# A change to a kernel

A Trainium2 kernel in raw Bass. Each change is traced through the code before it is run; then its result is given, and at the end why.

## The inputs

The reference program's inputs, by name, type and shape:

~~~text
x: float32 [50000, 128]
src: int32 [25000]
dst: int32 [25000]
L0_gnn_W1: float32 [128, 256]
L0_gnn_b1: float32 [256]
L0_gnn_W2: float32 [256, 128]
L0_gnn_b2: float32 [128]
L1_gnn_W_msg: float32 [128, 128]
L1_gnn_b_msg: float32 [128]
L1_gnn_W_att: float32 [256, 1]
L1_gnn_b_att: float32 [1]
L1_gnn_W_ih: float32 [384, 128]
L1_gnn_b_ih: float32 [384]
L1_gnn_W_hh: float32 [384, 128]
L1_gnn_b_hh: float32 [384]
L1_gnn_gamma: float32 [128]
L1_gnn_beta: float32 [128]
~~~

## The kernel

This version passes the check below. Parts that the changes do not touch are left out, as marked.

~~~python
from contextlib import ExitStack
import concourse.bass as bass
import numpy as np
from concourse import mybir
N = 50000
E = 25000
D = 128
P = 128
J = 4
GN = J * P
NG = -(-N // GN)
NP = NG * GN
NT = NG * J
TAIL = N - (NG - 1) * GN
U = 4
KEPT = 54
FREE = NG - KEPT
HS = 7
HU = 2 * HS
ET = -(-E // P)
EP = ET * P
EL = EP + P
QC = 4
QT = NT // QC
DM = D + 2
PAD_DST = 65535
SKIP = 1 << 20
SURE = 1e30
LN_EPS = 1e-5
BN_EPS = 1e-5
ALU = mybir.AluOpType
ACT = mybir.ActivationFunctionType
AX_X = mybir.AxisListType.X
F32 = mybir.dt.float32
I32 = mybir.dt.int32
F16 = mybir.dt.float16
BF16 = mybir.dt.bfloat16
class Group:
    def __init__(self, i, c, kept=None):
        self.i, self.c = i, c
        self.index = i * U + c
        self.fixed = isinstance(i, int)
        self.kept = self.index >= FREE if self.fixed else kept
    def slot(self, k):
        return self.c % k
    def done(self):
        return self.i * U + (self.c + 1)
    def freed(self, k):
        return self.i * U + (self.c + 1 - k)
    def dma(self, k, n=1):
        return self.i * (16 * n * (U // k)) + 16 * n * (self.c // k + 1)
    def dma_freed(self, k, n=1):
        return self.i * (16 * n * (U // k)) + 16 * n * (self.c // k)
def groups_of_slot(u, k):
    return len(range(u, NG, k))
def wait_all_dmas(eng, slots, n=1, groups=NG):
    for u, sem in enumerate(slots):
        eng.wait_ge(sem, 16 * n * len(range(u, groups, len(slots))))
def wait(eng, sem, value):
    if isinstance(value, int) and value <= 0:
        return
    eng.wait_ge(sem, value)
def in_register(eng, value):
    return value if isinstance(value, int) else eng.to_reg(value)
def run_pass(eng, step, lag, kept_only=False):
    def at(i, u, kept=None):
        def group_of(stage_lag):
            g = Group(i, u - stage_lag, kept)
            return None if g.fixed and not (FREE if kept_only else 0) <= g.index < NG else g
        return group_of
    first, border, last = -(-(lag + U) // U), FREE // U, NG // U
    if not kept_only:
        for t in range(first * U):
            step(at(t // U, t % U))
        with eng.Fori(first, border) as i:
            for u in range(U):
                step(at(i, u, False))
    for t in range(border * U, (border + first) * U):
        step(at(t // U, t % U))
    with eng.Fori(border + first, last) as i:
        for u in range(U):
            step(at(i, u, True))
    for t in range(last * U, NG + lag):
        step(at(t // U, t % U))
def build_gnn(nc, x, src, dst, w1, b1, w2, b2, wmsg, bmsg, watt, batt, wih, bih, whh, bhh, gamma, beta, out):
    ctx = ExitStack()
    with ctx:
        def sb(name, shape, dt=F32):
            return ctx.enter_context(nc.sbuf_tensor(name, shape, dt))
        def sem(name):
            return ctx.enter_context(nc.semaphore(name))
        def sems(name, k):
            return [sem(f"{name}{u}") for u in range(k)]
        XP = nc.dram_tensor("XP", [NG, P, J * D], F32).ap()
        G2 = nc.dram_tensor("G2", [NG, P, J * D], F32).ap()
        MT = nc.dram_tensor("MT", [NG, P, J * DM], F32).ap()
        SUM = nc.dram_tensor("SUM", [NG, P, J * D], F32).ap()
        SUMM = nc.dram_tensor("SUMM", [NG, P, J * DM], F32).ap()
        OWN = nc.dram_tensor("OWN", [NG, P, J * D], F32).ap()
        YT = nc.dram_tensor("YT", [NG, P, GN], F32).ap()
        HT = nc.dram_tensor("HT", [NG, P, GN], F32).ap()
        AD = nc.dram_tensor("AD", [NG, P, J], F32).ap()
        xp_rows = XP.rearrange("g p (j d) -> (g p j) d", d=D)
        g2_rows = G2.rearrange("g p (j d) -> (g p j) d", d=D)
        mt_rows = MT.rearrange("g p (j d) -> (g p j) d", d=DM)
        sum_rows = SUM.rearrange("g p (j d) -> (g p j) d", d=D)
        summ_rows = SUMM.rearrange("g p (j d) -> (g p j) d", d=DM)
        def group_of_table(table, g):
            return table[bass.ds(g.index, 1)].rearrange("a p n -> (a p) n")
        bank = [ctx.enter_context(nc.psum_tensor(f"bank{b}", [P, 512], F32)) for b in range(8)]
        bank_r, bank_n = (bank[2], bank[6]), (bank[5], bank[7])
        ident = sb("ident", [P, P])
        ones = sb("ones", [P, P])
        scale_diag = sb("scale_diag", [P, P])
        before = sb("before", [P, P])
        after = sb("after", [P, P])
        col_n = sb("col_n", [P, P])
        part_n = sb("part_n", [P, 1])
        tile_h = sb("tile_h", [P, NT], F16)
        tile_base = sb("tile_base", [P, NT])
        sum_row = sb("sum_row", [P, NT])
        w1_sb = sb("w1_sb", [P, 2 * P])
        w2_sb = sb("w2_sb", [P, 2, D])
        wm_sb = sb("wm_sb", [P, DM])
        wih_sb = sb("wih_sb", [P, 3 * D])
        whh_sb = sb("whh_sb", [P, 3 * D])
        b1_sb = sb("b1_sb", [P, 2])
        bih_sb = sb("bih_sb", [P, 3])
        bhh_sb = sb("bhh_sb", [P, 3])
        brz_sb = sb("brz_sb", [P, 2])
        gb_sb = sb("gb_sb", [P, 2])
        batt_sb = sb("batt_sb", [P, 1])
        b2_row = sb("b2_row", [P, D])
        bm_row = sb("bm_row", [P, DM])
        eps_sb = sb("eps_sb", [P, 2])
        ROWI = sb("ROWI", [P, NT], I32)
        LOC = sb("LOC", [P, NT])
        DINV = sb("DINV", [P, NT])
        slow = sb("slow", [P, 1])
        fast = sb("fast", [P, 1])
        slow_i = sb("slow_i", [P, 1], I32)
        def several(name, n, shape, dt=F32):
            return [sb(f"{name}{u}", shape, dt) for u in range(n)]
        zeros = sb("zeros", [P, J * DM])
        e_src = sb("e_src", [P, ET], I32)
        e_dst = sb("e_dst", [P, ET], I32)
# ... lines 147 to 160 left out
        def two(name, shape, dt=F32):
            return [sb(f"{name}{u}", shape, dt) for u in range(2)]
# ... lines 163 to 165 left out
        loc_g = several("loc_g", 2, [P, J])
        la = several("la", 2, [P, J])
        lg = several("lg", 2, [P, J])
        att = several("att", 2, [P, J])
        ad_out = several("ad_out", 4, [P, J])
        st6 = several("st6", 4, [P, J, 6])
        st_s = several("st_s", 4, [P, J])
        st_d = several("st_d", 4, [P, J])
        st_v = several("st_v", 4, [P, J])
        st_q = several("st_q", 4, [P, J])
        st_r = several("st_r", 4, [P, J])
        st_m = several("st_m", 4, [P, J])
        hsum = sb("hsum", [P, NG])
        hsq = sb("hsq", [P, NG])
        bn = sb("bn", [P, 8])
        gath = several("gath", 4, [P, J, DM])
        onehot = several("onehot", 2, [P, J, P])
        keep = sb("keep", [P, KEPT * GN])
        def kept(g, at=0, n=GN):
            return keep[:, bass.ds((g.index - FREE) * GN + at, n)]
        first_steps = ExitStack()
        def early(name, shape, dt=F32):
            return first_steps.enter_context(nc.sbuf_tensor(name, shape, dt))
        dst_e = early("dst_e", [P, ET], I32)
        src_e = early("src_e", [P, ET], I32)
        hi_i = early("hi_i", [P, ET], I32)
        lo_i = early("lo_i", [P, ET], I32)
        hi_f = early("hi_f", [P, ET])
        lo_f = early("lo_f", [P, ET])
        oh_hi = early("oh_hi", [P, HS, NT], BF16)
        oh_lo = early("oh_lo", [P, HS, P], BF16)
        cnt = early("cnt", [P, NT])
        deg = early("deg", [P, NT])
        root = early("root", [P, NT])
        t_a = early("t_a", [P, NT])
        t_b = early("t_b", [P, NT])
        tile_cnt = early("tile_cnt", [P, QC])
        start_i = early("start_i", [P, QC], I32)
        win_src = early("win_src", [P, QC, P], I32)
        win_dst = early("win_dst", [P, QC, P], I32)
        win_t = early("win_t", [P, QC, P], I32)
        win_u = early("win_u", [P, QC, P], I32)
        win_sf = early("win_sf", [P, QC, P])
        win_df = early("win_df", [P, QC, P])
        held = early("held", [P, 1])
        first_steps.close()
        pages = several("page", 28, [P, J * DM])[::-1]
        def names(*counts):
            left = iter(pages)
            return [[next(left)[:, 0:GN] for _ in range(n)] for n in counts]
        s_x, s_o = names(4, 4)
        a_x, a_xb, a_v, a_s, a_T, a_h0, a_h1, a_g, a_r = names(4, 4, 2, 2, 2, 2, 2, 4, 4)
        n_r, n_z, n_y, n_T = names(4, 4, 4, 4)
        n_m = pages[16:20]
        c_y, c_ad, c_h, c_a, c_r, c_z, c_u, c_n, c_t, c_d, c_e, c_sq, c_junk = names(4, 4, 4, 2, 2, 2, 2, 2, 1, 1, 2, 1, 1)
        o_h, o_y, o_t, o_o = names(4, 4, 4, 4)
        loaded = sem("loaded")
        w_loaded = sem("w_loaded")
        consts = sem("consts")
        zeroed = sem("zeroed")
        oh_ready = sem("oh_ready")
        oh_used = sem("oh_used")
        deg_plus = sem("deg_plus")
        rooted = sem("rooted")
        cnt_copied = sem("cnt_copied")
        tile_cnts = sem("tile_cnts")
        tile_cnts_sb = sem("tile_cnts_sb")
        starts = sem("starts")
        starts_sb = sem("starts_sb")
        windows = sem("windows")
        windows_f = sem("windows_f")
        windows_T = sem("windows_T")
        held_rows = sem("held_rows")
# ... lines 239 to 242 left out
        def gathered(n, g):
            return g.dma(4, J) + 16 * J * n * groups_of_slot(g.slot(4), 4)
# ... lines 245 to 261 left out
        W_LOADS = 15
        CONSTS = 9
        CLEARS = 1
        def general_clear(sp, n, table, width):
            flag = sp.value_load(slow_i[0:1, 0:1], min_val=0, max_val=1)
            with sp.If(flag > 0):
                with sp.Fori(0, NG) as g:
                    sp.dma_start(table[bass.ds(g, 1)].rearrange("a p n -> (a p) n"), zeros[:, 0:J * width])\
                      .then_inc(gen["clear"], 16)
        def general_pool(pool, n, rows, sums, width):
            q = gen
            flag = pool.value_load(slow_i[0:1, 0:1], min_val=0, max_val=1)
            with pool.If(flag > 0):
                pool.wait_ge(q["clear"], 16 * NG * (n + 1))
                last_row = pool.to_reg(NP - 1)
                with pool.Fori(0, ET) as t:
                    tiles = in_register(pool, t + (n * ET + 1))
                    pool.wait_ge(ready, 1)
                    pool.wait_ge(q["idx"], tiles)
                    pool.indirect_dma_start(e_msg[:, 0:width], None, rows, bass.IndirectOffsetOnAxis(ap=one_src[:, 0:1], axis=0),
                                            bounds_check=last_row, oob_is_err=False).then_inc(q["rows"], 16)
                    pool.indirect_dma_start(e_sum[:, 0:width], None, sums, bass.IndirectOffsetOnAxis(ap=one_tab[:, 0:1], axis=0),
                                            bounds_check=last_row, oob_is_err=False).then_inc(q["rows2"], 16)
                    if n == 2:
                        pool.indirect_dma_start(e_tgt[:, 0:width], None, rows, bass.IndirectOffsetOnAxis(ap=one_tab[:, 0:1], axis=0),
                                                bounds_check=last_row, oob_is_err=False).then_inc(q["attd"], 16)
                    pool.wait_ge(ready, 1)
                    pool.wait_ge(q["new"], tiles)
                    pool.indirect_dma_start(sums, bass.IndirectOffsetOnAxis(ap=one_out[:, 0:1], axis=0), e_new[:, 0:width], None,
                                            bounds_check=last_row, oob_is_err=False).then_inc(q["out"], 16)
                pool.wait_ge(q["out"], 16 * ET * (n + 1))
        def general_act(act, n):
            flag = act.value_load(slow_i[0:1, 0:1], min_val=0, max_val=1)
            with act.If(flag > 0):
                q = gen
                with act.Fori(0, ET) as t:
                    act.wait_ge(q["msg"], t + 1)
                    nc.scalar.activation(e_att[:, 1:2], e_att[:, 0:1], ACT.Sigmoid, bias=batt_sb[:, 0:1]).then_inc(q["att"], 1)
        def general_tensor(pe, n, width):
            flag = pe.value_load(slow_i[0:1, 0:1], min_val=0, max_val=1)
            q = gen
            with pe.If(flag > 0):
                with pe.Fori(0, ET) as t:
                    pe.wait_ge(q["idx"], t + (n * ET + 1))
                    nc.tensor.transpose(bank[5][:, 0:P], e_col[:], ident[:]).then_inc(q["colT"], 1)
                    pe.wait_ge(q["same"], t + (n * ET + 1))
                    nc.tensor.matmul(bank[6][:, 0:width], e_same[:], e_msg[:, 0:width], start=True, stop=True).then_inc(q["prod"], 1)
        def general_vector(dve, n, width, link):
            flag = dve.value_load(slow_i[0:1, 0:1], min_val=0, max_val=1)
            q = gen
            with dve.If(flag > 0):
                with dve.Fori(0, ET) as t:
                    nc.vector.tensor_copy(one_src[:], e_src[:, bass.ds(t, 1)])
                    nc.vector.tensor_copy(one_tab[:], e_dst[:, bass.ds(t, 1)])
                    nc.vector.tensor_copy(one_f[:, 0:1], e_dstf[:, bass.ds(t, 1)])
                    nc.vector.tensor_scalar(e_col[:], ones[:], e_dstf[:, bass.ds(t, 1)], None, ALU.mult).then_inc(q["idx"], 1)
                    dve.wait_ge(q["colT"], t + (n * ET + 1))
                    dve.wait_ge(q["idx"], t + (n * ET + 1))
                    nc.vector.tensor_scalar(e_same[:], bank[5][:, 0:P], one_f[:, 0:1], None, ALU.is_equal).then_inc(q["place"], 1)
                    dve.wait_ge(q["place"], t * 3 + (3 * n * ET + 1))
                    nc.vector.tensor_tensor_reduce(e_junk[:], e_same[:], after[:], 1.0, 0.0, ALU.mult, ALU.add, one_f[:, 1:2])\
# ... lines 323 to 328 left out
                    if n == 2:
# ... lines 330 to 332 left out
                        dve.wait_ge(q["att"], t + 1)
                        nc.vector.tensor_scalar(e_msg[:, 0:width], e_msg[:, 0:width], e_att[:, 1:2], None, ALU.mult).then_inc(q["same"], 1)
                    else:
                        dve.wait_ge(q["place"], t * 3 + (3 * n * ET + 3))
# ... lines 337 to 346 left out
        def _(sp):
# ... lines 348 to 361 left out
            with sp.Fori(0, KEPT) as i:
                sp.dma_start(keep[:, bass.ds(i * GN, GN)], x[bass.ds(i + FREE, 1)].rearrange("a p n -> (a p) n")).then_inc(kept_in, 16)
            def scale(group_of):
                if (g := group_of(0)) and not g.kept:
                    k = g.slot(4)
                    wait(sp, s_done, g.freed(4))
                    sp.dma_start(s_x[k], group_of_table(x, g)).then_inc(s_in[k], 16)
                if g := group_of(3):
                    k = g.slot(4)
                    done, half = in_register(sp, g.done()), in_register(sp, g.done() - FREE)
                    wait(sp, s_done, done)
                    if g.kept:
                        wait(sp, s_half, half)
                    sp.dma_start(group_of_table(XP, g), s_o[k]).then_inc(s_st[k], 16)
# ... lines 376 to 379 left out
            def conv(group_of):
                if (g := group_of(0)) and not g.kept:
                    k = g.slot(4)
                    wait(sp, a_xbs, g.freed(4))
                    sp.dma_start(a_x[k], group_of_table(x, g)).then_inc(a_in[k], 16)
                if g := group_of(6):
                    k = g.slot(4)
                    wait(sp, a_gs, g.done())
                    sp.dma_start(group_of_table(G2, g), a_g[k]).then_inc(a_st[k], 16)
                    wait(sp, a_rs, g.done())
                    sp.dma_start(group_of_table(OWN, g), a_r[k]).then_inc(a_st[k], 16)
# ... lines 391 to 409 left out
            def gru(group_of):
                if g := group_of(0):
                    k = g.slot(4)
                    wait(sp, c_las, g.freed(4))
                    sp.dma_start(c_ad[k], AD[bass.ds(g.index, 1)].rearrange("a p j -> a (p j)").to_broadcast([P, GN]))\
                      .then_inc(c_ina[k], 16)
                if g := group_of(2):
# ... lines 417 to 419 left out
                    sp.dma_start(c_y[k], group_of_table(YT, g)).then_inc(c_iny[k], 16)
                if (g := group_of(7)) and not g.kept:
                    k = g.slot(4)
                    wait(sp, c_hh, g.done())
                    sp.dma_start(group_of_table(HT, g), c_h[k]).then_inc(c_st[k], 16)
            run_pass(sp, gru, 7)
            wait_all_dmas(sp, c_st, 1, FREE)
            sp.wait_ge(c_sqs, NG)
            def final(group_of):
                if g := group_of(0):
                    k = g.slot(4)
                    if not g.kept:
                        wait(sp, o_tr, g.freed(4))
                        sp.dma_start(o_h[k], group_of_table(HT, g)).then_inc(o_inh[k], 16)
                    wait(sp, o_q, g.freed(4))
                    if g.kept:
                        wait(sp, o_tr, g.freed(4))
                    sp.dma_start(o_y[k], group_of_table(YT, g)).then_inc(o_iny[k], 16)
                if g := group_of(7):
                    k = g.slot(4)
                    wait(sp, o_oo, g.done())
                    sp.dma_start(group_of_table(out, g), o_o[k]).then_inc(o_st[k], 16)
            run_pass(sp, final, 7)
            wait_all_dmas(sp, o_st)
        @block.gpsimd
        def _(pool):
            exact = dict(allow_small_or_imprecise_dtypes=True)
            nc.gpsimd.iota(tile_h[:], [[1, NT]], base=0, channel_multiplier=0, **exact).then_inc(consts, 1)
            nc.gpsimd.iota(col_n[:], [[1, P]], base=0, channel_multiplier=0, **exact).then_inc(consts, 1)
            nc.gpsimd.iota(part_n[:], [[0, 1]], base=0, channel_multiplier=1, **exact).then_inc(consts, 1)
            nc.gpsimd.iota(tile_base[:], [[P, NT]], base=0, channel_multiplier=0, **exact).then_inc(consts, 1)
            nc.gpsimd.iota(sum_row[:], [[GN, NG], [1, J]], base=0, channel_multiplier=J, **exact).then_inc(consts, 1)
            nc.gpsimd.memset(ones[:], 1.0).then_inc(consts, 1)
            pool.wait_ge(consts, 6)
            for m, op, base, step in ((ident, ALU.is_equal, 0, -1), (before, ALU.is_gt, 0, 1)):
                nc.gpsimd.affine_select(out=m[:], in_=ones[:], compare_op=op, fill=0.0, base=base,
                                        pattern=[[step, P]], channel_multiplier=-step).then_inc(consts, 1)
            nc.gpsimd.affine_select(out=after[:], in_=ones[:], compare_op=ALU.is_gt, fill=0.0, base=0,
                                    pattern=[[-1, P]], channel_multiplier=1).then_inc(consts, 1)
            pool.wait_ge(starts_sb, 1)
            for arr, win in ((src, win_src), (dst, win_dst)):
                flat = arr.rearrange("(a b) -> a b", b=1)
                for c in range(QC):
                    nc.gpsimd.indirect_dma_start(win[0:QT, c, :], None, flat,
                                                 bass.IndirectOffsetOnAxis(ap=start_i[0:QT, c:c + 1], axis=0)).then_inc(windows, 16)
            def gathers(n, table, sum_table, width, used_rows):
                last_row = pool.to_reg(NP - 1)
                def step(group_of, rows):
                    g = group_of(0)
                    k = g.slot(4)
                    pair = rowi[k // 2]
                    copied = in_register(pool, g.i * (U // 2) + (g.c // 2 + 1) + n * (NG // 2))
                    used = in_register(pool, g.freed(4))
                    if k % 2 == 0:
                        reads = in_register(pool, gathered(n, g) - 16 * J)
# ... lines 475 to 477 left out
                        wait(pool, landed[k + 1], reads2)
                        nc.gpsimd.tensor_copy(pair[:], ROWI[:, bass.ds(g.index * J, 2 * J)]).then_inc(idx, 1)
                    pool.wait_ge(ready, 1)
                    if k % 2 == 0:
                        wait(pool, idx, copied)
                    wait(pool, used_rows, used)
                    for j in range(J):
                        nc.gpsimd.indirect_dma_start(gath[k][:, j, 0:width], None, rows,
                                                     bass.IndirectOffsetOnAxis(ap=pair[:, k % 2 * J + j:k % 2 * J + j + 1], axis=0),
                                                     bounds_check=last_row, oob_is_err=False).then_inc(landed[k], 16)
                flag = pool.value_load(slow_i[0:1, 0:1], min_val=0, max_val=1)
                with pool.If(flag < 1):
                    run_pass(pool, lambda group_of: step(group_of, table), 0)
                with pool.If(flag > 0):
                    run_pass(pool, lambda group_of: step(group_of, sum_table), 0)
                for u in range(4):
# ... lines 494 to 507 left out
        def _(act):
# ... lines 509 to 513 left out
            def scale(group_of):
                if g := group_of(0):
                    k = g.slot(4)
                    wait(act, s_done, g.freed(4))
                    if g.kept:
                        wait(act, s_half, g.freed(4) - FREE)
                    nc.scalar.activation(scl[k][:], DINV[:, bass.ds(g.index * J, J)], ACT.Copy).then_inc(s_dd, 1)
                    if not g.kept:
                        wait(act, s_in[k], g.dma(4))
# ... lines 523 to 579 left out
            def gru(group_of):
# ... lines 581 to 613 left out
                if g := group_of(5):
                    k = g.slot(4)
                    wait(act, c_hh, g.done())
                    wait(act, c_sqs, g.done() - 1)
                    n = TAIL if g.fixed and g.index == NG - 1 else GN
                    nc.scalar.activation(c_sq[0][:, 0:n], kept(g, 0, n) if g.kept else c_h[k], ACT.Square,
                                         accum_out=hsq[:, bass.ds(g.index, 1)]).then_inc(c_sqs, 1)
            act.wait_ge(bn_ok, 1)
            run_pass(act, gru, 5)
# ... lines 623 to 626 left out
            def final(group_of):
                if g := group_of(3):
                    k = g.slot(4)
                    wait(act, o_var, g.done())
                    nc.scalar.activation(st_q[k][:], st_v[k][:], ACT.Sqrt, bias=eps_sb[:, 0:1], scale=1.0 / D).then_inc(o_root, 1)
                if g := group_of(4):
                    k = g.slot(4)
                    wait(act, o_rs, g.done())
                    wait(act, o_st[k], g.dma_freed(4))
                    for j in range(J):
                        last = nc.scalar.activation(o_o[k][:, j * D:(j + 1) * D], bank[k][:, j * D:(j + 1) * D], ACT.Identity,
                                                    bias=st_m[k][:, j:j + 1], scale=st_r[k][:, j:j + 1])
                    last.then_inc(o_oo, 1)
            run_pass(act, final, 4)
        @block.vector
        def _(dve):
            count = [0]
            def link(ins):
                count[0] += 1
                ins.then_inc(dchain, 1)
                dve.wait_ge(dchain, count[0])
            nc.vector.memset(bm_row[:, D:DM], 0.0).then_inc(zeroed, 1)
            nc.vector.memset(eps_sb[:, 0:1], LN_EPS)
            link(nc.vector.memset(eps_sb[:, 1:2], BN_EPS))
            dve.wait_ge(loaded, 32)
            nc.vector.tensor_scalar(hi_i[:], dst_e[:], 7, None, ALU.logical_shift_right)
            link(nc.vector.tensor_scalar(lo_i[:], dst_e[:], P - 1, None, ALU.bitwise_and))
            nc.vector.tensor_copy(hi_f[:], hi_i[:])
            link(nc.vector.tensor_copy(lo_f[:], lo_i[:]))
            dve.wait_ge(consts, CONSTS)
            def one_hots(i):
                for c in range(HU):
                    if c % 2 == 0:
                        wait(dve, oh_used, i * HU + (c + 2 - HS))
                    s = c % HS
                    nc.vector.tensor_scalar(oh_hi[:, s, :], tile_h[:], hi_f[:, bass.ds(i * HU + c, 1)], None, ALU.is_equal)
                    nc.vector.tensor_scalar(oh_lo[:, s, :], tile_h[:, 0:P], lo_f[:, bass.ds(i * HU + c, 1)], None, ALU.is_equal)\
                      .then_inc(oh_ready, 1)
            one_hots(0)
            with dve.Fori(1, ET // HU) as i:
                one_hots(i)
            dve.wait_ge(oh_used, ET)
            nc.vector.tensor_scalar(deg[:], bank[0][:, 0:NT], 1.0, None, ALU.add).then_inc(deg_plus, 1)
            nc.vector.tensor_copy(cnt[:], bank[0][:, 0:NT]).then_inc(cnt_copied, 1)
            dve.wait_ge(rooted, 1)
            dve.wait_ge(deg_plus, 1)
            link(nc.vector.reciprocal(DINV[:], root[:]))
            link(nc.vector.tensor_tensor(t_a[:], DINV[:], DINV[:], ALU.mult))
            link(nc.vector.tensor_tensor(t_b[:], t_a[:], deg[:], ALU.mult))
            link(nc.vector.tensor_scalar(t_a[:], t_b[:], -0.5, 1.5, ALU.mult, ALU.add))
            nc.vector.tensor_tensor(DINV[:], DINV[:], t_a[:], ALU.mult).then_inc(dinv_ready, 1)
            dve.wait_ge(tile_cnts, 1)
            nc.vector.tensor_copy(tile_cnt[0:QT, :], bank[1][0:QT, 0:QC]).then_inc(tile_cnts_sb, 1)
            dve.wait_ge(starts, 1)
            nc.vector.tensor_copy(start_i[0:QT, :], bank[2][0:QT, 0:QC]).then_inc(starts_sb, 1)
            dve.wait_ge(windows, 16 * 2 * QC)
            q = slice(0, QT)
            def table_row(to, of, tmp):
                link(nc.vector.tensor_scalar(to, of, P - 1, 2, ALU.bitwise_and, ALU.logical_shift_left))
                link(nc.vector.tensor_scalar(tmp, of, 7, J - 1, ALU.logical_shift_right, ALU.bitwise_and))
                link(nc.vector.tensor_tensor(to, to, tmp, ALU.bitwise_or))
                link(nc.vector.tensor_scalar(tmp, of, 9, 9, ALU.logical_shift_right, ALU.logical_shift_left))
                link(nc.vector.tensor_tensor(to, to, tmp, ALU.bitwise_or))
            table_row(win_t[q], win_src[q], win_u[q])
            nc.vector.tensor_copy(win_sf[q], win_t[q])
            nc.vector.tensor_copy(win_df[q], win_dst[q]).then_inc(windows_f, 1)
            dve.wait_ge(windows_T, 1)
            link(nc.vector.tensor_tensor(LOC[:], bank[4][:, 0:NT], tile_base[:], ALU.subtract))
            link(nc.vector.tensor_scalar(t_a[:], LOC[:], 0.0, None, ALU.is_ge))
            link(nc.vector.scalar_tensor_tensor(t_b[:], LOC[:], float(P), t_a[:], ALU.is_lt, ALU.mult))
            nc.vector.tensor_reduce(held[:], t_b[:], AX_X, ALU.add).then_inc(held_rows, 1)
            link(nc.vector.scalar_tensor_tensor(t_a[:], t_b[:], -float(SKIP), bank[3][:, 0:NT], ALU.mult, ALU.add))
            link(nc.vector.tensor_scalar(t_a[:], t_a[:], float(SKIP), None, ALU.add))
            dve.wait_ge(held_sum, 1)
            nc.vector.tensor_scalar(slow[:], bank[5][:, 0:1], float(E), None, ALU.not_equal)
            nc.vector.tensor_scalar(slow_i[:], bank[5][:, 0:1], float(E), None, ALU.not_equal)
            link(nc.vector.tensor_scalar(fast[:], bank[5][:, 0:1], float(E), None, ALU.is_equal))
            link(nc.vector.tensor_scalar(t_b[:], sum_row[:], slow[:, 0:1], None, ALU.mult))
            link(nc.vector.scalar_tensor_tensor(ROWI[:], t_a[:], fast[:, 0:1], t_b[:], ALU.mult, ALU.add))
            link(nc.vector.tensor_scalar(held[:], part_n[:], slow[:, 0:1], None, ALU.mult))
            link(nc.vector.tensor_scalar(LOC[:], LOC[:], fast[:, 0:1], held[:, 0:1], ALU.mult, ALU.add))
            dve.wait_ge(w_loaded, 16 * W_LOADS)
            nc.vector.tensor_tensor(brz_sb[:], bih_sb[:, 0:2], bhh_sb[:, 0:2], ALU.add).then_inc(bn_ok, 1)
            table_row(e_src[:], src_e[:], hi_i[:])
            table_row(e_dst[:], dst_e[:], hi_i[:])
            nc.vector.tensor_copy(e_rowf[:], e_dst[:])
            link(nc.vector.tensor_copy(e_dstf[:], dst_e[:]))
# ... lines 714 to 716 left out
            def scale(group_of):
                if g := group_of(0):
                    k = g.slot(4)
                    wait(dve, s_dd, g.done())
                    wait(dve, s_st[k], g.dma_freed(4))
                    for j in range(3):
                        last = nc.vector.tensor_scalar(s_o[k][:, j * D:(j + 1) * D], kept(g, j * D, D),
                                                       scl[k][:, j:j + 1], None, ALU.mult)
                    last.then_inc(s_half, 1)
            dve.wait_ge(kept_in, 16 * KEPT)
            run_pass(dve, scale, 0, kept_only=True)
            general_vector(dve, 0, D, link)
            wait_all_dmas(dve, s_st)
            tile_of_slot = col_n[:].unsqueeze(1).to_broadcast([P, J, P])
            row_b2 = b2_row[:].unsqueeze(1).to_broadcast([P, J, D])
            def by_tile(rows):
                return rows.rearrange("p (j d) -> p j d", j=J)
            def one_hot(g, used, made):
                wait(dve, used, g.freed(2))
                nc.vector.tensor_tensor(onehot[g.slot(2)][:], tile_of_slot,
                                        LOC[:, bass.ds(g.index * J, J)].unsqueeze(2).to_broadcast([P, J, P]),
                                        ALU.is_equal).then_inc(made, 1)
            def conv(group_of):
                if g := group_of(0):
                    one_hot(g, a_agg, a_oh)
                if g := group_of(1):
                    k = g.slot(4)
                    wait(dve, a_scaled, g.freed(4))
                    nc.vector.tensor_copy(scl[k][:], DINV[:, bass.ds(g.index * J, J)]).then_inc(s_dd, 1)
                    if not g.kept:
                        wait(dve, a_in[k], g.dma(4))
# ... lines 748 to 756 left out
                if g := group_of(5):
                    k = g.slot(4)
                    nc.vector.tensor_copy(scl2[k][:], DINV[:, bass.ds(g.index * J, J)]).then_inc(n_dd, 1)
                    wait(dve, a_out, g.done())
                    wait(dve, a_st[k], g.dma_freed(4, 2))
# ... lines 762 to 779 left out
            def norm(group_of):
# ... lines 781 to 791 left out
                if g := group_of(0):
                    one_hot(g, n_agg, n_oh)
                    k = g.slot(4)
                    wait(dve, n_zz, g.freed(4))
                    nc.vector.tensor_copy(scl2[k][:], DINV[:, bass.ds(g.index * J, J)]).then_inc(n_dd, 1)
                if g := group_of(6):
                    k = g.slot(4)
# ... lines 799 to 815 left out
            def row_stats(g, rows_of, s6, used):
                k = g.slot(4)
                wait(dve, used, g.freed(4))
                for j in range(J):
                    last = nc.vector.bn_stats(st6[k][:, j, :], rows_of(j))
                last.then_inc(s6, 1)
# ... lines 822 to 847 left out
            def gru(group_of):
                if g := group_of(1):
                    one_hot(g, c_agg, c_oh)
                if g := group_of(0):
                    k = g.slot(2)
                    wait(dve, c_las, g.freed(2))
                    nc.vector.tensor_copy(loc_g[k][:], LOC[:, bass.ds(g.index * J, J)]).then_inc(c_dd, 1)
                if g := group_of(3):
                    k = g.slot(2)
# ... lines 857 to 862 left out
                if g := group_of(0):
# ... lines 864 to 868 left out
                    for j in range(J):
                        last = nc.vector.scalar_tensor_tensor(c_junk[0][:, j * P:(j + 1) * P], col_n[:], loc_g[k][:, j:j + 1],
                                                              by_row[:, :, j:j + 1].rearrange("p n a -> p (n a)"), ALU.is_equal, ALU.mult,
                                                              accum_out=la[k][:, j:j + 1])
                    last.then_inc(c_las, 1)
# ... lines 874 to 891 left out
                if g := group_of(4):
# ... lines 893 to 897 left out
                    if not g.kept:
                        wait(dve, c_st[g.slot(4)], g.dma_freed(4))
                        wait(dve, c_sqs, g.freed(4))
                    n = TAIL if g.fixed and g.index == NG - 1 else GN
                    if n < GN:
                        nc.vector.tensor_tensor(kept(g, n, GN - n), c_e[k][:, n:GN], c_n[k][:, n:GN], ALU.add)
                    h = kept(g, 0, n) if g.kept else c_h[g.slot(4)]
                    nc.vector.scalar_tensor_tensor(h, c_e[k][:, 0:n], 1.0, c_n[k][:, 0:n], ALU.mult, ALU.add,
                                                   accum_out=hsum[:, bass.ds(g.index, 1)]).then_inc(c_hh, 1)
            run_pass(dve, gru, 4)
            dve.wait_ge(c_sqs, NG)
            dve.wait_ge(c_hh, NG)
            nc.vector.tensor_reduce(bn[:, 0:1], hsum[:], AX_X, ALU.add)
            link(nc.vector.tensor_reduce(bn[:, 1:2], hsq[:], AX_X, ALU.add))
            link(nc.vector.tensor_scalar(bn[:, 0:1], bn[:, 0:1], 1.0 / N, None, ALU.mult))
            link(nc.vector.tensor_tensor(bn[:, 4:5], bn[:, 0:1], bn[:, 0:1], ALU.mult))
            link(nc.vector.scalar_tensor_tensor(bn[:, 4:5], bn[:, 1:2], 1.0 / N, bn[:, 4:5], ALU.mult, ALU.subtract))
            nc.vector.tensor_scalar(bn[:, 2:3], bn[:, 4:5], 0.0, None, ALU.max).then_inc(bn_v, 1)
            dve.wait_ge(bn_r, 1)
            link(nc.vector.reciprocal(bn[:, 4:5], bn[:, 3:4]))
            link(nc.vector.tensor_tensor(bn[:, 5:6], gb_sb[:, 0:1], bn[:, 4:5], ALU.mult))
            link(nc.vector.tensor_tensor(bn[:, 7:8], bn[:, 5:6], bn[:, 0:1], ALU.mult))
            link(nc.vector.tensor_tensor(bn[:, 6:7], gb_sb[:, 1:2], bn[:, 7:8], ALU.subtract))
            nc.vector.tensor_scalar(scale_diag[:], ident[:], bn[:, 5:6], None, ALU.mult).then_inc(bn_ok, 1)
            wait_all_dmas(dve, c_st, 1, FREE)
            def final(group_of):
                if g := group_of(2):
                    k = g.slot(4)
                    wait(dve, o_tr, g.done())
                    row_stats(g, lambda j: bank[k][:, j * D:(j + 1) * D], o_s6, o_oo)
                normaliser(group_of(2), group_of(3), o_s6, o_sd, o_root, o_dq, o_var, o_rs)
                if g := group_of(0):
                    k = g.slot(4)
                    wait(dve, o_tr, g.freed(4))
                    if g.kept:
                        nc.vector.tensor_scalar(o_t[k], kept(g), bn[:, 5:6], bn[:, 6:7], ALU.mult, ALU.add).then_inc(o_q, 1)
                    else:
                        wait(dve, o_iny[k], g.dma(4))
                        nc.vector.tensor_scalar(o_t[k], o_y[k], bn[:, 6:7], None, ALU.add).then_inc(o_q, 1)
            run_pass(dve, final, 3)
        @block.tensor
        def _(pe):
            def count_edges(i, first, last):
                for c in range(HU):
                    pe.wait_ge(oh_ready, i * HU + (c + 1))
                    nc.tensor.matmul(bank[0][:, 0:NT], oh_lo[:, c % HS, :], oh_hi[:, c % HS, :], start=first and c == 0,
                                     stop=last and c == HU - 1, skip_group_check=True).then_inc(oh_used, 1)
            count_edges(0, True, False)
            with pe.Fori(1, ET // HU - 1) as i:
                count_edges(i, False, False)
            count_edges(ET // HU - 1, False, True)
            pe.wait_ge(consts, CONSTS)
            pe.wait_ge(cnt_copied, 1)
            for c in range(QC):
                last = nc.tensor.matmul(bank[1][0:QT, c:c + 1], cnt[:, c * QT:(c + 1) * QT], ones[:, 0:1], start=True, stop=True)
            last.then_inc(tile_cnts, 1)
            pe.wait_ge(tile_cnts_sb, 1)
            for c in range(QC):
                for b in range(c):
                    nc.tensor.matmul(bank[2][0:QT, c:c + 1], ones[0:QT, 0:QT], tile_cnt[0:QT, b:b + 1], start=(b == 0), stop=False)
                last = nc.tensor.matmul(bank[2][0:QT, c:c + 1], before[0:QT, 0:QT], tile_cnt[0:QT, c:c + 1], start=(c == 0), stop=True)
            last.then_inc(starts, 1)
            pe.wait_ge(windows_f, 1)
            for win, b in ((win_sf, 3), (win_df, 4)):
                for c in range(QC):
                    last = nc.tensor.transpose(bank[b][:, c * QT:(c + 1) * QT], win[0:QT, c, :], ident[0:QT, 0:QT])
            last.then_inc(windows_T, 1)
            pe.wait_ge(held_rows, 1)
            nc.tensor.matmul(bank[5][:, 0:1], ones[:], held[:], start=True, stop=True).then_inc(held_sum, 1)
            pe.wait_ge(w_loaded, 16 * W_LOADS)
            pe.wait_ge(ready, 1)
            general_tensor(pe, 0, D)
            def sums(n, g, made, agg):
                k = g.slot(2)
                wait(pe, made, g.done())
                wait(pe, landed[g.slot(4)], gathered(n, g))
                for j in range(J):
                    last = nc.tensor.matmul(bank[k][:, j * D:(j + 1) * D], onehot[k][:, j, :], gath[g.slot(4)][:, j, 0:D],
                                            start=True, stop=True)
                last.then_inc(agg, 1)
            def conv(group_of):
# ... lines 979 to 981 left out
                if g := group_of(2):
                    wait(pe, a_scaled, g.done())
                    wait(pe, a_trc, g.done() - 1)
                    for j in range(J):
                        last = nc.tensor.transpose(bank[2][:, j * P:(j + 1) * P], a_s[g.slot(2)][:, j * D:(j + 1) * D], ident[:])
                    last.then_inc(a_tr, 1)
                if g := group_of(3):
                    wait(pe, a_trc, g.done())
                    wait(pe, a_relu, g.done() - 1)
                    for h in range(2):
                        last = nc.tensor.matmul(bank[3 + h][:], w1_sb[:, h * P:(h + 1) * P], a_T[g.slot(2)], start=True, stop=True)
                    last.then_inc(a_hid, 1)
                if g := group_of(4):
# ... lines 995 to 997 left out
                    for j in range(J):
                        for h, rows in enumerate((a_h0, a_h1)):
                            last = nc.tensor.matmul(bank[5 + k][:, j * D:(j + 1) * D], rows[k][:, j * P:(j + 1) * P],
                                                    w2_sb[:, h, :], start=(h == 0), stop=(h == 1))
                    last.then_inc(a_out, 1)
# ... lines 1003 to 1005 left out
            def norm(group_of):
# ... lines 1007 to 1009 left out
                if g := group_of(3):
# ... lines 1011 to 1013 left out
                    for j in range(J):
                        last = nc.tensor.transpose(bank[2 + k][:, j * P:(j + 1) * P], n_y[g.slot(4)][:, j * D:(j + 1) * D], ident[:])
                    last.then_inc(n_tr, 1)
                if g := group_of(5):
                    wait(pe, n_trc, g.done())
                    if g.kept:
                        wait(pe, n_hk, g.freed(2) - FREE)
                        nc.tensor.matmul(bank[6 + g.slot(2)][:], whh_sb[:, 2 * D:3 * D], n_T[g.slot(4)],
                                         start=True, stop=True).then_inc(n_hn, 1)
                    wait(pe, n_mc, g.done() - 1)
                    for j in range(J):
# ... lines 1025 to 1031 left out
            def gru(group_of):
                if g := group_of(3):
# ... lines 1034 to 1038 left out
                    wait(pe, c_aT, g.done())
                    nc.tensor.matmul(bank_r[k][:], wih_sb[:, 0:D], a, start=False, stop=True).then_inc(c_pr, 1)
                    if not g.kept:
                        wait(pe, c_t1, g.done() - 1)
                        nc.tensor.matmul(bank[4][:], whh_sb[:, 2 * D:3 * D], y, start=True, stop=True).then_inc(c_ph, 1)
                    wait(pe, c_t2, g.freed(2))
                    nc.tensor.matmul(bank_n[k][:], wih_sb[:, 2 * D:3 * D], a, start=True, stop=True).then_inc(c_pi, 1)
                    wait(pe, c_zs, g.done() - 1)
                    nc.tensor.matmul(bank[3][:], whh_sb[:, D:2 * D], y, start=True, stop=False)
                    nc.tensor.matmul(bank[3][:], wih_sb[:, D:2 * D], a, start=False, stop=True).then_inc(c_pz, 1)
                if g := group_of(1):
                    k = g.slot(2)
# ... lines 1051 to 1076 left out
_INS = ["x", "src", "dst", "W1", "b1", "W2", "b2", "W_msg", "b_msg", "W_att", "b_att", "W_ih", "b_ih", "W_hh", "b_hh", "gamma", "beta"]
def kernel(**inputs):
# ... lines 1079 to 1086 left out
    def columns(v):
        return np.ascontiguousarray(v.reshape(-1, P).T)
# ... lines 1089 to 1096 left out
    args = [nc.dram_tensor(f"in_{k}", arrays[k].shape, mybir.dt.from_np(arrays[k].dtype), kind="ExternalInput").ap() for k in _INS]
    result = nc.dram_tensor("out_y", [NG, P, J * D], F32, kind="ExternalOutput").ap()
# ... lines 1099 to 1103 left out
~~~

## The check

Each version is built for the chip and then run in the instruction-level simulator with its race detector on. The run must end, and the outputs must be finite and agree with the reference within bounds. A version can fail by a data race, a semaphore race, a deadlock, NaN or inf, wrong values, a read of memory that it has not written, or a refusal by the build. The simulator fills memory that was never written with NaN and refuses most reads of bytes that still belong to an earlier tile.

## Change 1, to the kernel above

~~~diff
--- before.py
+++ after.py
@@ -15,9 +15,11 @@
 U = 4
 KEPT = 54
 FREE = NG - KEPT
-HS = 7
-HU = 2 * HS
+HB = 8
+HS = 2
 ET = -(-E // P)
+HN = -(-ET // HB)
+NO_TILE = 511
 EP = ET * P
 EL = EP + P
 QC = 4
@@ -116,7 +118,6 @@
         after = sb("after", [P, P])
         col_n = sb("col_n", [P, P])
         part_n = sb("part_n", [P, 1])
-        tile_h = sb("tile_h", [P, NT], F16)
         tile_base = sb("tile_base", [P, NT])
         sum_row = sb("sum_row", [P, NT])
         w1_sb = sb("w1_sb", [P, 2 * P])
@@ -190,10 +191,8 @@
         src_e = early("src_e", [P, ET], I32)
         hi_i = early("hi_i", [P, ET], I32)
         lo_i = early("lo_i", [P, ET], I32)
-        hi_f = early("hi_f", [P, ET])
-        lo_f = early("lo_f", [P, ET])
-        oh_hi = early("oh_hi", [P, HS, NT], BF16)
-        oh_lo = early("oh_lo", [P, HS, P], BF16)
+        hi_f = early("hi_f", [P, HN, HB], F16)
+        lo_f = early("lo_f", [P, HN, HB], F16)
         cnt = early("cnt", [P, NT])
         deg = early("deg", [P, NT])
         root = early("root", [P, NT])
@@ -208,6 +207,9 @@
         win_sf = early("win_sf", [P, QC, P])
         win_df = early("win_df", [P, QC, P])
         held = early("held", [P, 1])
+        col_h = early("col_h", [P, NT, HB], F16)
+        oh_lo = early("oh_lo", [P, HS, P, HB], BF16)
+        oh_hi = early("oh_hi", [P, HS, NT, HB], BF16)
         first_steps.close()
         pages = several("page", 28, [P, J * DM])[::-1]
         def names(*counts):
@@ -444,7 +446,7 @@
         @block.gpsimd
         def _(pool):
             exact = dict(allow_small_or_imprecise_dtypes=True)
-            nc.gpsimd.iota(tile_h[:], [[1, NT]], base=0, channel_multiplier=0, **exact).then_inc(consts, 1)
+            nc.gpsimd.iota(col_h[:], [[1, NT], [0, HB]], base=0, channel_multiplier=0, **exact).then_inc(consts, 1)
             nc.gpsimd.iota(col_n[:], [[1, P]], base=0, channel_multiplier=0, **exact).then_inc(consts, 1)
             nc.gpsimd.iota(part_n[:], [[0, 1]], base=0, channel_multiplier=1, **exact).then_inc(consts, 1)
             nc.gpsimd.iota(tile_base[:], [[P, NT]], base=0, channel_multiplier=0, **exact).then_inc(consts, 1)
@@ -651,21 +653,18 @@
             dve.wait_ge(loaded, 32)
             nc.vector.tensor_scalar(hi_i[:], dst_e[:], 7, None, ALU.logical_shift_right)
             link(nc.vector.tensor_scalar(lo_i[:], dst_e[:], P - 1, None, ALU.bitwise_and))
-            nc.vector.tensor_copy(hi_f[:], hi_i[:])
-            link(nc.vector.tensor_copy(lo_f[:], lo_i[:]))
+            link(nc.vector.memset(hi_f[:, HN - 1, :], NO_TILE))
+            link(nc.vector.memset(lo_f[:, HN - 1, :], 0.0))
+            nc.vector.tensor_copy(hi_f[:].rearrange("p n b -> p (n b)")[:, 0:ET], hi_i[:])
+            link(nc.vector.tensor_copy(lo_f[:].rearrange("p n b -> p (n b)")[:, 0:ET], lo_i[:]))
             dve.wait_ge(consts, CONSTS)
-            def one_hots(i):
-                for c in range(HU):
-                    if c % 2 == 0:
-                        wait(dve, oh_used, i * HU + (c + 2 - HS))
-                    s = c % HS
-                    nc.vector.tensor_scalar(oh_hi[:, s, :], tile_h[:], hi_f[:, bass.ds(i * HU + c, 1)], None, ALU.is_equal)
-                    nc.vector.tensor_scalar(oh_lo[:, s, :], tile_h[:, 0:P], lo_f[:, bass.ds(i * HU + c, 1)], None, ALU.is_equal)\
-                      .then_inc(oh_ready, 1)
-            one_hots(0)
-            with dve.Fori(1, ET // HU) as i:
-                one_hots(i)
-            dve.wait_ge(oh_used, ET)
+            for n in range(HN):
+                slot = n % HS
+                wait(dve, oh_used, n + 1 - HS)
+                nc.vector.tensor_tensor(oh_lo[:, slot], col_h[:, 0:P, :], lo_f[:, n:n + 1, :].to_broadcast([P, P, HB]), ALU.is_equal)
+                nc.vector.tensor_tensor(oh_hi[:, slot], col_h[:], hi_f[:, n:n + 1, :].to_broadcast([P, NT, HB]), ALU.is_equal)\
+                  .then_inc(oh_ready, 1)
+            dve.wait_ge(oh_used, HN)
             nc.vector.tensor_scalar(deg[:], bank[0][:, 0:NT], 1.0, None, ALU.add).then_inc(deg_plus, 1)
             nc.vector.tensor_copy(cnt[:], bank[0][:, 0:NT]).then_inc(cnt_copied, 1)
             dve.wait_ge(rooted, 1)
@@ -937,15 +936,13 @@
             run_pass(dve, final, 3)
         @block.tensor
         def _(pe):
-            def count_edges(i, first, last):
-                for c in range(HU):
-                    pe.wait_ge(oh_ready, i * HU + (c + 1))
-                    nc.tensor.matmul(bank[0][:, 0:NT], oh_lo[:, c % HS, :], oh_hi[:, c % HS, :], start=first and c == 0,
-                                     stop=last and c == HU - 1, skip_group_check=True).then_inc(oh_used, 1)
-            count_edges(0, True, False)
-            with pe.Fori(1, ET // HU - 1) as i:
-                count_edges(i, False, False)
-            count_edges(ET // HU - 1, False, True)
+            for n in range(HN):
+                slot = n % HS
+                pe.wait_ge(oh_ready, n + 1)
+                for c in range(HB):
+                    last = nc.tensor.matmul(bank[0][:, 0:NT], oh_lo[:, slot, :, c], oh_hi[:, slot, :, c],
+                                            start=n == 0 and c == 0, stop=n == HN - 1 and c == HB - 1, skip_group_check=True)
+                last.then_inc(oh_used, 1)
             pe.wait_ge(consts, CONSTS)
             pe.wait_ge(cnt_copied, 1)
             for c in range(QC):
~~~

### Trace

1. The hunks, in order.
   - Constants: HS 7→2, HU gone, HB=8, NO_TILE=511. ET=196, so HN=25.
   - `tile_h` (784 B) removed.
   - `hi_f`, `lo_f` become [P,25,8] F16. The old `oh_hi`, `oh_lo` declarations go.
   - New `col_h` [P,392,8] F16, `oh_lo` [P,2,128,8] and `oh_hi` [P,2,392,8] BF16, placed last in the early region.
   - The first iota now fills `col_h`.
   - DVE: two memsets, two copies into flat views, a loop of 25 with two tensor_tensor each, final wait `oh_used` ≥ 25.
   - PE: 25 trips of 8 matmuls into bank[0], one increment of `oh_used` per trip.

2. Do the constants still count? 25·8=200 columns against ET=196, so four columns 196..199 are padding. The old loops ran 14 trips of 14, also 196 columns. CONSTS stays 9: five iotas, one memset, three affine_selects. `pool.wait_ge(consts, 6)` still follows six increments.

3. Who writes the padding? `memset(hi_f[:, HN - 1, :], NO_TILE)` covers flat columns 192..199, and the `lo_f` memset does the same with 0.0. Both are linked, so each has completed before the copies into `[:, 0:ET]` rewrite 192..195. Columns 0..191 come only from the copies. Every byte of trip 24 is therefore written. The `hi_f` copy carries no increment itself. The `lo_f` copy after it on DVE's in-order queue is linked, as `hi_i`/`lo_i` were just before. VectorE is stated to be strict FIFO, and another DVE instruction stands between the `hi_f` copy and its first reader, together with a completion wait. Closed.

4. Are the values exact? Tile numbers reach 391, PAD_DST>>7 is 511, low parts reach 127; all are integers below 2048 and exact in fp16. 511 matches no entry of `col_h`, 0..391. NO_TILE is a Python int given to an F16 memset. Should it be taken as raw bits, the value would be a tiny subnormal, which equals neither 0 nor any tile number either. Padding columns of `oh_hi` are thus all zero and their products add nothing, whatever `lo_f` holds.

5. Does the iota fill the right layout? `[[1, NT], [0, HB]]` gives element (t,b) the value t, 3136 elements, matching [P,392,8]. `col_h[:, 0:P, :]` gives 0..127. DVE waits `consts` ≥ 9 before its first read. Closed by `dve.wait_ge(consts, CONSTS)`.

6. Are the tensor_tensor operands legal? Out `oh_lo[:, slot]` is [P,128,8]; in0 is [P,128,8]; in1 is [P,1,8] broadcast with step 0 to [P,128,8]. The hi form is [P,392,8] throughout. All inputs are in SBUF and start at partition 0, so the different-quadrant hazard on the Trainium skill's VectorE page does not arise. Both inputs are F16 and the result 0 or 1 is exact in BF16. Shapes agree.

7. Slot handshake.
   - n=0: slot 0, wait value −1, skipped. n=1: slot 1, value 0, skipped.
   - n=2: slot 0, wait `oh_used` ≥ 1, reached by the last matmul of trip 0.
   - n=12: slot 0, wait ≥ 11, meaning trips 0..10 are done; trip 10 was slot 0's last user.
   - n=24: slot 0, wait ≥ 23, meaning trip 22 is done.
   
   PE trip n waits `oh_ready` ≥ n+1. The increment sits on `oh_hi`, the second instruction, and `oh_lo` precedes it on the FIFO engine. On PE the increment sits on the eighth matmul; the Trainium skill's TensorE page says matmuls start and end in program order, so it covers the seven before. LDWEIGHTS may be pulled ahead of in-flight matmuls, so could one read slot 0 of the next trip too soon? Its data wait is the `pe.wait_ge(oh_ready, n + 1)` in front of it. No cycle: DVE runs at most two ahead and PE needs only the current trip. Each semaphore has one incrementing engine.

8. Matmul operands: `oh_lo[:, slot, :, c]` is [128,128] with step 8 elements, `oh_hi[:, slot, :, c]` is [128,392] with step 8. Partitions come from dim 0, and the step lies inside the range given for fast weight load. The strides cost time, not correctness. Output is 392 fp32 = 1568 B, within one 2048 B bank.

9. Accumulation: `start` holds only at n=0, c=0 and covers all 128 partitions and 392 columns; `stop` at n=24, c=7. The other 199 add. Column n·8+c pairs the same edge in both operands, so bank[0][lo,hi] counts as before. DVE reads bank[0] after `oh_used` ≥ 25, the exact total of increments. Closed.

10. Early region in bytes: four I32 arrays 3136; `hi_f`+`lo_f` 800; five [P,NT] 7840; `tile_cnt`+`start_i` 32; six windows 12288; `held` 4. That is 24100. Then `col_h` 6272 to 30372, `oh_lo` 4096 to 34468, `oh_hi` 12544 to 47012. The pages take 28·2080=58240, so the peak does not grow and the persistent part loses 784.

11. The pages alias this region, and the old early part ended near 32148. What newly overlaps? The list is reversed: `s_x` is page27..24, starting at 49920; `s_o` is page23..20, from 41600. SP loads `s_x` for groups 0..3 with skipped waits, perhaps while the one-hots run. Is `s_x` touched? 49920 exceeds 47012, with 2908 B to spare, more than rounding 19 early tensors before the end up to 64 B could add. Closed.

12. `s_o[1]`, `s_o[2]`, `s_o[3]` (45760, 43680, 41600) do overlap `oh_hi` slot 1, bytes 40740..47012. Their writers in the scale pass scale rows by DINV. DINV's final write comes after `dve.wait_ge(oh_used, HN)`, which covers trip 23, the last on slot 1, and increments `dinv_ready`. ACT's copy from DINV must follow that; its opening lines 509 to 513 are left out, but printed ACT work reads DINV first through `scl`. DVE's own kept-group writes come after the same wait in its queue. The XP stores only read after those writers.

13. Do late readers of early buffers collide with scale? `t_a`, `t_b`, the windows and `held` end at 24100, below 41600. `src_e`, `dst_e` and `hi_i` stay in bytes 0..3136. The conv pages below 41600 are reached only by later compute passes; conv's unguarded SP loads use `a_x`, again page27..24. No new collision there.

14. Leftover names: no printed line still uses `tile_h`, `HU` or the old 2-D `hi_f`. Left-out lines cannot be judged.

15. Weighing: no fault was found in counts, shapes, values, space or handshake. The riskiest new access is the scale pass writing `s_o[1..3]` over `oh_hi` slot 1. It is ordered by `dve.wait_ge(oh_used, HN)` ahead of the DINV chain, with ACT's own wait in left-out lines. The remaining doubt is that wait and the builder's handling of the int memset. The forecast is a pass.

Verdict before the run: it passes the check (chance of passing: 88 in 100).

### Result

The version passed the check. It also gave the right result on a Trainium2 chip.

## Why change 1 passed

A near version read memory that it had not written, or went out of bounds:

~~~text
RuntimeError: Attempt to read data for sbuf tensor start_i (id: 127) accessed memory that's potentially conflicting with
  - page20 (line 91, 
~~~

From that version to this one:

~~~diff
--- before.py
+++ after.py
@@ -17,5 +17,5 @@
 FREE = NG - KEPT
 HB = 8
-HS = 3
+HS = 2
 ET = -(-E // P)
 HN = -(-ET // HB)
@@ -194,7 +194,4 @@
         hi_f = early("hi_f", [P, HN, HB], F16)
         lo_f = early("lo_f", [P, HN, HB], F16)
-        col_h = early("col_h", [P, NT, HB], F16)
-        oh_hi = early("oh_hi", [P, HS, NT, HB], BF16)
-        oh_lo = early("oh_lo", [P, HS, P, HB], BF16)
         cnt = early("cnt", [P, NT])
         deg = early("deg", [P, NT])
@@ -211,4 +208,7 @@
         win_df = early("win_df", [P, QC, P])
         held = early("held", [P, 1])
+        col_h = early("col_h", [P, NT, HB], F16)
+        oh_lo = early("oh_lo", [P, HS, P, HB], BF16)
+        oh_hi = early("oh_hi", [P, HS, NT, HB], BF16)
         first_steps.close()
         pages = several("page", 28, [P, J * DM])[::-1]
~~~

The easiest place to break is the overlay of `early` tensors and `pages`. After `first_steps.close()` the pages start again at the region's base, so `s_o[3]` is `page20`, bytes 41600 to 43680, counted without padding.

This version places `col_h`, `oh_lo` and `oh_hi` after `held`. `start_i` and the windows stay below byte 24100. Under `s_o` lies only slot 1 of `oh_hi`, 40740 to 47012. Its last reader is PE trip 23, and `dve.wait_ge(oh_used, HN)` stands before the work that ends in `dinv_ready`.

The near version has `HS = 3` and puts 6272 + 18816 + 6144 = 31232 bytes ahead of `cnt`. `start_i` then begins at 3936 + 31232 + 7840 + 16 = 43024, inside `page20`. The message names that pair: a read of `start_i` conflicting with `page20`. `start_i` is written after `dinv_ready` and read by the Pool `indirect_dma_start` calls, so waiting for DINV does not protect it. The other party is likely ACT's scaling into `s_o[3]` for group 3, on left-out lines.

The deciding rule comes from code and message: bytes shared with a page must be finished before that page's first write. The run on the chip also gave the right result.

The trace in hindsight. The forecast was right. Steps 10 to 13 decided it: they placed the new buffers under the pages, found the overlap of `s_o[1]` to `s_o[3]` with slot 1 of `oh_hi`, and kept the windows at or below 24100. Step 11 is false in "rounding 19 early tensors before the end": 22 early tensors precede `oh_hi`. At up to 64 B each that is 1408 B, still under the 2908 B spare. Step 12 rested on left-out ACT lines for the order after DINV. The pass found no fault in that order. The passing check and the chip result also settle the integer memset of `NO_TILE`, insofar as any effect would show in the outputs.

To carry over. When early buffers that later pages overlay are enlarged or moved, recompute the addresses of every tensor declared after them, and check that each one's last reader finishes before the wait that releases the overlapping page's first writer.
